# Router prologue of the experts part: new home for the block-indicator scratch, earlier first load of the second expert weights, and rearranged filler matmuls on the tensor engine

A Trainium2 kernel in raw Bass, reviewed for correctness before it was run.

## The reference

~~~python
import numpy as np
import jax
import jax.numpy as jnp
def _softmax(x, axis=-1):
    return jax.nn.softmax(x, axis=axis)
def _gelu(x):
    return jax.nn.gelu(x, approximate=True)
def _silu(x):
    return jax.nn.silu(x)
def _sigmoid(x):
    return jax.nn.sigmoid(x)
def _layernorm(x, axis=-1, eps=1e-05):
    m = jnp.mean(x, axis=axis, keepdims=True)
    v = jnp.var(x, axis=axis, keepdims=True)
    return (x - m) / jnp.sqrt(v + eps)
def _scatter_add(tgt, idx, src, axis=0):
    return tgt.at[idx].add(src)
def _segment_sum(src, seg, n):
    return jax.ops.segment_sum(src, seg, n)
kernel_name = 'mk_conv_preact_d4_conv_nchw2048_r4_1588b6'
def setup_inputs(seed: int=0):
    np.random.seed(seed)
    _w = jnp.asarray
    def _rec_inputs():
        import jax
        import jax.numpy as jnp
        _gk = jax.random.key(seed)
        x = -0.0003929 + 0.9999 * jax.random.normal(jax.random.fold_in(_gk, 1), (4, 512, 16, 32), jnp.float32)
        return x
    x = _rec_inputs()
    def _L0_conv_setup():
        import jax, jax.numpy as jnp
        import numpy as np
        B, T, H, DH = (4, 512, 16, 32)
        D = H * DH
        F = 1024
        E = 8
        TOP_K = 2
        key = jax.random.key(seed)
        ks = jax.random.split(key, 5)
        s_in = 1.0 / np.sqrt(D)
        s_f = 1.0 / np.sqrt(F)
        return {'stm': jax.random.normal(ks[0], (B, T, H, DH), dtype=jnp.float32), 'gate_w': jax.random.normal(ks[1], (E, D), dtype=jnp.float32) * s_in, 'w1': jax.random.normal(ks[2], (E, F, D), dtype=jnp.float32) * s_in, 'w2': jax.random.normal(ks[3], (E, D, F), dtype=jnp.float32) * s_f, 'w3': jax.random.normal(ks[4], (E, F, D), dtype=jnp.float32) * s_in}
    _L0_conv_all = _L0_conv_setup()
    _L0_conv_in = {k: v for k, v in _L0_conv_all.items() if k in ('gate_w', 'w1', 'w2', 'w3')}
    del _L0_conv_all
    def _L1_conv_setup():
        import jax, jax.numpy as jnp
        import numpy as np
        B, L, H, D = (4, 512, 16, 32)
        KERNEL_SIZES = (3, 7, 15)
        C = H * D
        def _causal_dwconv(x_flat, w):
            k = w.shape[-1]
            return jax.lax.conv_general_dilated(x_flat, w, window_strides=(1,), padding=[(k - 1, 0)], dimension_numbers=('NCH', 'OIH', 'NCH'), feature_group_count=x_flat.shape[1])
        key = jax.random.key(seed)
        k0, k1, k2, k3, k4 = jax.random.split(key, 5)
        x = jax.random.normal(k0, (B, L, H, D), dtype=jnp.float32)
        w3 = jax.random.normal(k1, (C, 1, 3), dtype=jnp.float32) * 0.02
        w7 = jax.random.normal(k2, (C, 1, 7), dtype=jnp.float32) * 0.02
        w15 = jax.random.normal(k3, (C, 1, 15), dtype=jnp.float32) * 0.02
        bound = 1.0 / np.sqrt(3 * D)
        w_mix = jax.random.uniform(k4, (D, 3 * D), dtype=jnp.float32, minval=-bound, maxval=bound)
        return {'x': x, 'w3': w3, 'w7': w7, 'w15': w15, 'w_mix': w_mix}
    _L1_conv_all = _L1_conv_setup()
    _L1_conv_in = {k: v for k, v in _L1_conv_all.items() if k in ('w3', 'w7', 'w15', 'w_mix')}
    del _L1_conv_all
    def _L2_conv_setup():
        import jax, jax.numpy as jnp
        import numpy as np
        B, L, H, D = (4, 512, 16, 32)
        KERNEL_SIZES = (3, 7, 15)
        C = H * D
        def _causal_dwconv(x_flat, w):
            k = w.shape[-1]
            return jax.lax.conv_general_dilated(x_flat, w, window_strides=(1,), padding=[(k - 1, 0)], dimension_numbers=('NCH', 'OIH', 'NCH'), feature_group_count=x_flat.shape[1])
        key = jax.random.key(seed)
        k0, k1, k2, k3, k4 = jax.random.split(key, 5)
        x = jax.random.normal(k0, (B, L, H, D), dtype=jnp.float32)
        w3 = jax.random.normal(k1, (C, 1, 3), dtype=jnp.float32) * 0.02
        w7 = jax.random.normal(k2, (C, 1, 7), dtype=jnp.float32) * 0.02
        w15 = jax.random.normal(k3, (C, 1, 15), dtype=jnp.float32) * 0.02
        bound = 1.0 / np.sqrt(3 * D)
        w_mix = jax.random.uniform(k4, (D, 3 * D), dtype=jnp.float32, minval=-bound, maxval=bound)
        return {'x': x, 'w3': w3, 'w7': w7, 'w15': w15, 'w_mix': w_mix}
    _L2_conv_all = _L2_conv_setup()
    _L2_conv_in = {k: v for k, v in _L2_conv_all.items() if k in ('w3', 'w7', 'w15', 'w_mix')}
    del _L2_conv_all
    def _L3_conv_setup():
        import jax, jax.numpy as jnp
        import numpy as np
        B, L, H, D = (4, 512, 16, 32)
        KERNEL_SIZES = (3, 7, 15)
        C = H * D
        def _causal_dwconv(x_flat, w):
            k = w.shape[-1]
            return jax.lax.conv_general_dilated(x_flat, w, window_strides=(1,), padding=[(k - 1, 0)], dimension_numbers=('NCH', 'OIH', 'NCH'), feature_group_count=x_flat.shape[1])
        key = jax.random.key(seed)
        k0, k1, k2, k3, k4 = jax.random.split(key, 5)
        x = jax.random.normal(k0, (B, L, H, D), dtype=jnp.float32)
        w3 = jax.random.normal(k1, (C, 1, 3), dtype=jnp.float32) * 0.02
        w7 = jax.random.normal(k2, (C, 1, 7), dtype=jnp.float32) * 0.02
        w15 = jax.random.normal(k3, (C, 1, 15), dtype=jnp.float32) * 0.02
        bound = 1.0 / np.sqrt(3 * D)
        w_mix = jax.random.uniform(k4, (D, 3 * D), dtype=jnp.float32, minval=-bound, maxval=bound)
        return {'x': x, 'w3': w3, 'w7': w7, 'w15': w15, 'w_mix': w_mix}
    _L3_conv_all = _L3_conv_setup()
    _L3_conv_in = {k: v for k, v in _L3_conv_all.items() if k in ('w3', 'w7', 'w15', 'w_mix')}
    del _L3_conv_all
    return {'x': x, 'L0_conv_gate_w': _L0_conv_in['gate_w'], 'L0_conv_w1': _L0_conv_in['w1'], 'L0_conv_w2': _L0_conv_in['w2'], 'L0_conv_w3': _L0_conv_in['w3'], 'L1_conv_w3': _L1_conv_in['w3'], 'L1_conv_w7': _L1_conv_in['w7'], 'L1_conv_w15': _L1_conv_in['w15'], 'L1_conv_w_mix': _L1_conv_in['w_mix'], 'L2_conv_w3': _L2_conv_in['w3'], 'L2_conv_w7': _L2_conv_in['w7'], 'L2_conv_w15': _L2_conv_in['w15'], 'L2_conv_w_mix': _L2_conv_in['w_mix'], 'L3_conv_w3': _L3_conv_in['w3'], 'L3_conv_w7': _L3_conv_in['w7'], 'L3_conv_w15': _L3_conv_in['w15'], 'L3_conv_w_mix': _L3_conv_in['w_mix']}
def reference(x, L0_conv_gate_w, L0_conv_w1, L0_conv_w2, L0_conv_w3, L1_conv_w3, L1_conv_w7, L1_conv_w15, L1_conv_w_mix, L2_conv_w3, L2_conv_w7, L2_conv_w15, L2_conv_w_mix, L3_conv_w3, L3_conv_w7, L3_conv_w15, L3_conv_w_mix):
    import jax
    import jax.numpy as jnp
    def _L0_conv_ref(stm, gate_w, w1, w2, w3):
        import jax, jax.numpy as jnp
        import numpy as np
        B, T, H, DH = (4, 512, 16, 32)
        D = H * DH
        F = 1024
        E = 8
        TOP_K = 2
        b, t, h, dh = stm.shape
        d = h * dh
        x = stm.reshape(b * t, d)
        logits = x @ gate_w.T
        top_logit, top_idx = jax.lax.top_k(logits, TOP_K)
        gw = jax.nn.softmax(top_logit.astype(jnp.float32), axis=1).astype(x.dtype)
        out = jnp.zeros_like(x)
        n_expert = w1.shape[0]
        for e in range(n_expert):
            we = jnp.sum(jnp.where(top_idx == e, gw, jnp.zeros_like(gw)), axis=1)
            gate = jax.nn.silu(x @ w1[e].T)
            up = x @ w3[e].T
            y = gate * up @ w2[e].T
            out = out + we[:, None] * y
        return out.reshape(b, t, h, dh)
    def _L1_conv_ref(x, w3, w7, w15, w_mix):
        import jax, jax.numpy as jnp
        import numpy as np
        B, L, H, D = (4, 512, 16, 32)
        KERNEL_SIZES = (3, 7, 15)
        C = H * D
        def _causal_dwconv(x_flat, w):
            k = w.shape[-1]
            return jax.lax.conv_general_dilated(x_flat, w, window_strides=(1,), padding=[(k - 1, 0)], dimension_numbers=('NCH', 'OIH', 'NCH'), feature_group_count=x_flat.shape[1])
        b, l, h, d = x.shape
        n_scales = 3
        x_flat = x.reshape(b, l, h * d).transpose(0, 2, 1)
        outs = [_causal_dwconv(x_flat, w) for w in (w3, w7, w15)]
        y = jnp.concatenate(outs, axis=1)
        y = y.reshape(b, h, n_scales * d, l).transpose(0, 3, 1, 2)
        return jnp.einsum('blhm,dm->blhd', y, w_mix)
    def _L2_conv_ref(x, w3, w7, w15, w_mix):
        import jax, jax.numpy as jnp
        import numpy as np
        B, L, H, D = (4, 512, 16, 32)
        KERNEL_SIZES = (3, 7, 15)
        C = H * D
        def _causal_dwconv(x_flat, w):
            k = w.shape[-1]
            return jax.lax.conv_general_dilated(x_flat, w, window_strides=(1,), padding=[(k - 1, 0)], dimension_numbers=('NCH', 'OIH', 'NCH'), feature_group_count=x_flat.shape[1])
        b, l, h, d = x.shape
        n_scales = 3
        x_flat = x.reshape(b, l, h * d).transpose(0, 2, 1)
        outs = [_causal_dwconv(x_flat, w) for w in (w3, w7, w15)]
        y = jnp.concatenate(outs, axis=1)
        y = y.reshape(b, h, n_scales * d, l).transpose(0, 3, 1, 2)
        return jnp.einsum('blhm,dm->blhd', y, w_mix)
    def _L3_conv_ref(x, w3, w7, w15, w_mix):
        import jax, jax.numpy as jnp
        import numpy as np
        B, L, H, D = (4, 512, 16, 32)
        KERNEL_SIZES = (3, 7, 15)
        C = H * D
        def _causal_dwconv(x_flat, w):
            k = w.shape[-1]
            return jax.lax.conv_general_dilated(x_flat, w, window_strides=(1,), padding=[(k - 1, 0)], dimension_numbers=('NCH', 'OIH', 'NCH'), feature_group_count=x_flat.shape[1])
        b, l, h, d = x.shape
        n_scales = 3
        x_flat = x.reshape(b, l, h * d).transpose(0, 2, 1)
        outs = [_causal_dwconv(x_flat, w) for w in (w3, w7, w15)]
        y = jnp.concatenate(outs, axis=1)
        y = y.reshape(b, h, n_scales * d, l).transpose(0, 3, 1, 2)
        return jnp.einsum('blhm,dm->blhd', y, w_mix)
    def _gn(v, G=32, eps=1e-05):
        B_, C_, H_, W_ = v.shape
        g = v.reshape(B_, G, C_ // G, H_, W_)
        m = jnp.mean(g, axis=(2, 3, 4), keepdims=True)
        s = jnp.var(g, axis=(2, 3, 4), keepdims=True)
        return ((g - m) / jnp.sqrt(s + eps)).reshape(v.shape)
    def _ln_c(v, eps=1e-06):
        m = jnp.mean(v, axis=1, keepdims=True)
        s = jnp.var(v, axis=1, keepdims=True)
        return (v - m) / jnp.sqrt(s + eps)
    def _ln_t(v, eps=1e-05):
        m = jnp.mean(v, axis=-1, keepdims=True)
        s = jnp.var(v, axis=-1, keepdims=True)
        return (v - m) / jnp.sqrt(s + eps)
    def _to_tokens(v):
        B_, C_, H_, W_ = v.shape
        return v.reshape(B_, C_, H_ * W_).transpose(0, 2, 1)
    def _from_tokens(t, like):
        B_, C_, H_, W_ = like.shape
        return t.transpose(0, 2, 1).reshape(B_, C_, H_, W_)
    x = x + _L0_conv_ref(_gn(x), L0_conv_gate_w, L0_conv_w1, L0_conv_w2, L0_conv_w3)
    x = x + _L1_conv_ref(_gn(x), L1_conv_w3, L1_conv_w7, L1_conv_w15, L1_conv_w_mix)
    x = x + _L2_conv_ref(_gn(x), L2_conv_w3, L2_conv_w7, L2_conv_w15, L2_conv_w_mix)
    x = x + _L3_conv_ref(_gn(x), L3_conv_w3, L3_conv_w7, L3_conv_w15, L3_conv_w_mix)
    return x
_drawn_inputs = setup_inputs
def setup_inputs(seed=0):
    import zlib
    import numpy as np
    out = dict(_drawn_inputs(seed))
    spreads = {}
    factors = {'L1_conv_w3': 5.098,
     'L1_conv_w7': 3.57,
     'L2_conv_w3': 5.104,
     'L2_conv_w7': 3.575,
     'L3_conv_w3': 5.106,
     'L3_conv_w7': 3.576}
    for name, (base, spread) in spreads.items():
        noise = np.random.default_rng([zlib.crc32(name.encode()), seed]).standard_normal(out[name].shape)
        drawn = base * np.exp(spread * noise) if base else spread * noise
        out[name] = jnp.asarray(drawn.astype(out[name].dtype))
    for name, factor in factors.items():
        out[name] = (out[name] * factor).astype(out[name].dtype)
    return out
~~~

## The kernel before

This version passed the check below.

Parts that the change does not touch are left out, as marked.

~~~python
import concourse.bass as bass
from concourse import mybir
from contextlib import ExitStack
from dataclasses import dataclass
P = 128
BATCH, SEQ, D, F, E = 4, 512, 512, 1024, 8
QUARTERS = SEQ // P
TILES = BATCH * QUARTERS
TOKENS = BATCH * SEQ
TOP_K = 2
KD = D // P
KF = F // P
GROUP = SEQ // 32
GROUP_LANES = GROUP // QUARTERS
EPS = 1e-5
MAX_BLOCKS = (TOP_K * TOKENS + E * (P - 1)) // P
COLUMNS = MAX_BLOCKS + 3
PARTS_OF_WEIGHT = 2
LOW = -3.0e38
FREE = 1
LAYERS, HEADS, HD = 3, 16, 32
SCALES = (3, 7, 15)
GROUPS = D // HD
COLS = SEQ
SPAN = GROUP_LANES
SPANS = COLS // SPAN
GROUP_SIZE = GROUP * D
PAIR = 2
LEAD = 4
SCALE_AT = (0, (SCALES[0] + 8) * HD, (SCALES[0] + SCALES[1] + 16) * HD)
LAGS = (sum(SCALES) + 8 * len(SCALES)) * HD
CHUNKS_PER_LAYER = GROUPS * HD // P
CHUNKS = 2 * (E - 1)
FILTERS_FREE = 128
ROW_OF_FILTERS = CHUNKS * P // HD * 2 * LAGS + (QUARTERS - 1) * HD
# ... lines 36 to 57 left out
HEAD_ORDER = (11, 12, 6, 13, 14, 15, 10, 7, 8, 9, 0, 1, 2, 3, 4, 5)
LAYER_ORDER = ([(h, pair) for pair in range(2) for h in HEAD_ORDER[:3]] + [(h, None) for h in HEAD_ORDER[3:13]]
               + [(h, pair) for pair in range(2) for h in (3, 4, 5)])
LAYER_TASKS = len(LAYER_ORDER)
TAIL = LAYER_TASKS - 6
EARLY = 6
TASKS = [(l, h, pair) for l in range(LAYERS) for h, pair in LAYER_ORDER]
PIECES = [(j, pair) for pair in range(2) for j in range(1, 7)] + [(j, None) for j in (11, 12, 7, 8, 9, 10, 13, 14, 15, 0)]
HALVES = 6
def same_batches(pair, other):
    return pair is None or other is None or pair == other
PIECE_OF = {(j, pair): max(i for i, (group, part) in enumerate(PIECES) if group == j and same_batches(part, pair))
            for j in range(GROUPS) for pair in (0, 1, None)}
EARLY_AT = {PIECE_OF[12, None]: range(3), PIECE_OF[10, None]: range(3, EARLY)}
# ... lines 72 to 75 left out
RING = 36
RING_PLACE = {11: 0, 12: 14, 6: 28, 13: 0, 14: 14, 15: 0, 10: 14, 7: 28, 8: 0, 9: 16, 0: 8, 1: 24, 2: 0, 3: 14, 4: 19, 5: 28}
HEAD_SEQUENCE = [(l, h) for l in range(LAYERS) for h in HEAD_ORDER]
RING_AFTER, RING_COUNT = [], []
# ... lines 80 to 85 left out
TILE_SLOT = {1: 0, 6: 0, 2: 1, 4: 2, 5: 3, 7: 4, 0: 4, 3: 5}
SLOTS = 6
SHARES = ((1, 0), (2, 0), (1, 1), (2, 1), (4, None), (5, None), (7, None), (3, None), (6, None), (0, None))
SHARE_AFTER_PIECE = {5: (1,), 9: (2,), 11: (3,), 17: (4,), 18: (5,), 21: (6, 7, 8)}
SHARE_AFTER_TASK = {9: (9,)}
SHARE_AFTER_PLACE = {8: (9,)}
SHARE_OF = {(t, pair): max(i for i, (tile, part) in enumerate(SHARES) if tile == t and same_batches(part, pair))
# ... lines 93 to 98 left out
BANKS = 5
SCALED = 2
SQUARES = 6
SQUARE_AT = {**{h: h - 10 for h in range(11, 16)}, **{h: h - 6 for h in range(6, 11)}, **{h: h for h in range(5)}, 5: 0}
REDUCTIONS = ((8, range(11, 16), None), (12, range(6, 11), None), (15, range(0, 3), None),
              (17, range(3, 5), 0), (18, range(5, 6), 0), (20, range(3, 5), 1), (21, range(5, 6), 1))
PARTS = len(REDUCTIONS)
PART_END = (5, 7)
SQUARE_AFTER = {h: parts for hs, parts in (((6, 11, 12, 13, 14, 15), 0), ((7, 8, 9, 10), 1), ((0, 1, 2, 3, 4), 2), ((5,), 3))
                for h in hs}
LANE_SUMMED, LANE_BEGUN, LANE_MEANS = (5, 13, 23, 28), (5, 13, 28, 31), (1, 2, 5, 5)
LANE_CENTRED, LANE_VARIANCE, LANE_STEPS = 16, 17, 18
STAT_FIRST, STAT_VARIANCE, STAT_STEPS = 2, 4, 5
TURNS = {(3, 1): (9,), (3, 2): (10, 11), (4, 1): (12, 13), (4, 2): (14, 15), (5, 1): (16,), (5, 2): (17, 18),
         (6, 1): (19,), (6, 2): (20, 21)}
STORES = ((9, 11, 16, range(BATCH)), (13, 6, 11, range(BATCH)), (19, 0, 6, range(PAIR)),
          (19, 0, 3, range(PAIR, BATCH)), (22, 3, 6, range(PAIR, BATCH)))
def build(nc, x, gate_wT, w13T, w2T, taps, mixT, out):
    f32, f32r, i32, u32 = mybir.dt.float32, mybir.dt.float32r, mybir.dt.int32, mybir.dt.uint32
    ALU, ACT, AX = mybir.AluOpType, mybir.ActivationFunctionType, mybir.AxisListType
    acc = nc.dram_tensor("acc", [TOKENS + P, D], f32).ap()
    filters = nc.dram_tensor("filters", [QUARTERS, HD, ROW_OF_FILTERS], f32).ap()
    with ExitStack() as ctx:
        def sb(name, shape, dt=f32):
            return ctx.enter_context(nc.sbuf_tensor(name, shape, dt))
        def sem(name):
            return ctx.enter_context(nc.semaphore(name))
# ... lines 126 to 161 left out
def experts_part(nc, block, lasting_ctx, x, gate_wT, w13T, w2T, acc, taps, mixT, filters, lasting):
    f32, f32r, i32, u32 = mybir.dt.float32, mybir.dt.float32r, mybir.dt.int32, mybir.dt.uint32
    ALU, ACT, AX = mybir.AluOpType, mybir.ActivationFunctionType, mybir.AxisListType
# ... lines 165 to 169 left out
    normal = nc.dram_tensor("normal", [TOKENS, D], f32).ap()
    normal_rows = normal.rearrange("(b p q) n -> b p q n", b=BATCH, q=QUARTERS)
    with ExitStack() as ctx:
        def sb(name, shape, dt=f32):
            return ctx.enter_context(nc.sbuf_tensor(name, shape, dt))
        def ps(name, shape):
            return ctx.enter_context(nc.psum_tensor(name, shape, f32))
        def sem(name):
            return lasting_ctx.enter_context(nc.semaphore(name))
        front = sb("front", [P, 2 * KD * 2 * F + KD * P], f32r)
        w13_hi, w13_lo = (front[:, n * KD * 2 * F:(n + 1) * KD * 2 * F].rearrange("p (k t n) -> p k t n", k=KD, t=2) for n in range(2))
        xT_hi = front[:, 2 * KD * 2 * F:].rearrange("p (k n) -> p k n", k=KD)
        rows = sb("rows", [P, TILES, D])
        w13_raw = sb("w13_raw", [P, KD, 2, F])
        w2_raw = sb("w2_raw", [P, KF, D])
        w2_hi = sb("w2_hi", [P, KF, D], f32r)
# ... lines 186 to 192 left out
        hidden = sb("hidden", [P, F])
        from_row = sb("from_row", [P, COLUMNS], i32)
        fetch = sb("fetch", [P, 1], i32)
        gate_sb = sb("gate_sb", [P, KD, E])
        early_w2 = w2_raw[:, :, :].rearrange("p k n -> p (k n)")
        late_rows = rows[:, :, :].rearrange("p i n -> p (i n)")
        filter_sb = late_rows[:, 0:4 * LAGS].rearrange("p (i s n) -> p i s n", i=2, s=2)
        taps_sb = late_rows[:, 4 * LAGS:4 * LAGS + CHUNKS * sum(SCALES)].rearrange("p (c k) -> p c k", c=CHUNKS)
        mix_at = 4 * LAGS + CHUNKS * sum(SCALES)
        mix_sb = late_rows[:, mix_at:mix_at + CHUNKS * 3 * HD].rearrange("p (c s d) -> p c s d", c=CHUNKS, s=3)
        gate_xT = early_w2.rearrange("p (s k n) -> p s k n", s=2, k=KD)
        place = w2_hi[:, :, :].rearrange("p k n -> p (k n)").rearrange("p (j i s) -> p j i s", j=TOP_K, s=P)
        id_block = w2_lo[:, :, :].rearrange("p k n -> p (k n)")[:, 0:TOP_K * TILES * COLUMNS].rearrange(
            "p (j i c) -> p j i c", j=TOP_K, i=TILES)
        at_block = early_w2[:, 0:TOP_K * TILES * COLUMNS].rearrange("p (j i c) -> p j i c", j=TOP_K, i=TILES)
        weight_block = w2_lo[:, :, :].rearrange("p k n -> p (k n)")[:, TOP_K * TILES * COLUMNS:(1 + PARTS_OF_WEIGHT) * TOP_K * TILES * COLUMNS].rearrange(
            "p (j i v c) -> p j i v c", j=TOP_K, i=TILES, v=PARTS_OF_WEIGHT)
        weight_part = sb("weight_part", [P, PARTS_OF_WEIGHT, TOP_K, TILES], f32r)
        pad_row = y_row[:, :]
        row_id = sb("row_id", [P, COLUMNS])
        no_row = sb("no_row", [P, COLUMNS])
        bn = sb("bn", [P, BATCH, QUARTERS, 6])
        mv = sb("mv", [P, BATCH, 2])
        gmv = sb("gmv", [P, BATCH, 2])
        dev = sb("dev", [P, BATCH, 2])
        rstd = sb("rstd", [P, BATCH, 4])
        ids = sb("ids", [P, TILES])
        pad_id = sb("pad_id", [P, 1])
        rev = sb("rev", [P, E])
        thresholds = sb("thresholds", [P, TILES])
        eq, score, pick1, pick2, lg2, mask, slot = (
            hidden[:, n * P:(n + 1) * P].rearrange("p (i e) -> p i e", e=E) for n in range(7))
        both_picks, both_slots = (hidden[:, n * P:(n + 2) * P].rearrange("p (j i e) -> p j i e", j=TOP_K, e=E) for n in (2, 0))
        restart, totals, running = (
            silu[:, n * P:(n + 1) * P].rearrange("p (e i) -> p e i", i=TILES) for n in range(3))
        from_here, ones, slot_row = (silu[:, n * P:(n + 1) * P] for n in range(3, 6))
        best = silu[:, 6 * P:7 * P].rearrange("p (n i) -> p n i", n=8)
        over = silu[:, 7 * P:8 * P].rearrange("p (e n) -> p e n", e=E)
        nblocks = sb("nblocks", [P, 4, E])
        slot_id = sb("slot_id", [P, TOP_K, TILES], i32)
        slot_low = sb("slot_low", [P, TOP_K, TILES])
        slot_base = sb("slot_base", [P, TOP_K, TILES])
# ... lines 235 to 302 left out
        def load_w13(eng, e, k):
            eng.dma_start(w13_raw[:, k], w13T[bass.ds(e, 1), k].rearrange("o p t n -> (o p) t n"))\
               .then_inc(w13_in[k], 16)
        def load_w2(eng, e, half):
            k = slice(half * KF // 2, (half + 1) * KF // 2)
            eng.dma_start(w2_raw[:, k], w2T[bass.ds(e, 1), :, k].rearrange("o p t n -> (o p) t n"))\
               .then_inc(w2_in[half], 16)
        def all_blocks(eng, new_expert, body, after_first):
            def one_expert(e, first):
                if not isinstance(e, int):
                    new_expert(e, first)
                body(e, first, True)
                after_first(e, first)
                last = last_block_of(eng, table, e)
# ... lines 317 to 323 left out
        def _(sp):
            for b in range(BATCH):
                sp.dma_start(rows[:, b * QUARTERS:(b + 1) * QUARTERS, 0:D], x_rows[b]).then_inc(x_in[b], 16)
            for k in range(KD):
                load_w13(sp, 0, k)
            for b in range(BATCH):
                sp.wait_ge(normed, b + 1)
                sp.dma_start(normal_rows[b], rows[:, b * QUARTERS:(b + 1) * QUARTERS, 0:D]).then_inc(normal_out, 16)
            sp.wait_ge(normal_out, 16 * BATCH)
            sp.wait_ge(logits, BATCH)
            sp.dma_start(taps_sb, taps).then_inc(taps_in, 16)
            sp.dma_start(mix_sb, mixT).then_inc(taps_in, 16)
            load_w2(sp, 0, 1)
            sp.wait_ge(row_in, 16)
            sp.wait_ge(weight_block_ok, PARTS_OF_WEIGHT * TOP_K)
            load_w2(sp, 0, 0)
            with sp.Fori(1, E) as e:
                for k in range(KD):
                    sp.wait_ge(w13_ok, (e - 1) * KD + k + 1)
                    if k >= 2:
                        sp.wait_ge(w13_in[k - 2], 16 * (e + 1))
                    load_w13(sp, e, k)
                for half in range(2):
                    sp.wait_ge(w2_ok, (e - 1) * 2 + half + 1)
                    sp.wait_ge(w13_in[KD - 2 + half], 16 * (e + 1))
                    load_w2(sp, e, half)
                for i in range(2):
                    wait_apart(sp, filter_ok, e * 2 + (i - 1), sp_passed)
                    for q in range(QUARTERS):
                        sp.dma_start(by_group(q)[:, bass.ds(e * 8 + (4 * i - 8), P // HD)],
                                     filter_sb[:, i].rearrange("p s n -> p (s n)")).then_inc(filters_out, 16)
        @block.gpsimd
        def _(pool):
            steps = [0]
            def step(ins):
                steps[0] += 1
                ins.then_inc(pool_step, 1)
                pool.wait_ge(pool_step, steps[0])
            step(nc.gpsimd.memset(ident[:, :], 0.0))
            step(nc.gpsimd.affine_select(out=ident[:, :], in_=ident[:, :], compare_op=ALU.not_equal, fill=1.0,
                                         base=0, pattern=[[-1, P]], channel_multiplier=1))
            nc.gpsimd.memset(lasting.whole[:, :], 1.0 / GROUP_SIZE).then_inc(consts, 1)
            step(nc.gpsimd.memset(group_mean[:, :], 1.0 / GROUP_LANES))
            blocks = group_mean[:, :].rearrange("p (a c) -> p a c", c=GROUP_LANES)
# ... lines 368 to 370 left out
            step(nc.gpsimd.affine_select(out=blocks, in_=blocks, compare_op=ALU.is_ge, fill=0.0,
                                         base=GROUP_LANES - 1,
                                         pattern=[[GROUP_LANES, P // GROUP_LANES], [0, GROUP_LANES]],
                                         channel_multiplier=-1))
            nc.gpsimd.memset(ones, 1.0).then_inc(consts, 1)
            step(nc.gpsimd.memset(from_here, 1.0))
            step(nc.gpsimd.affine_select(out=from_here, in_=from_here, compare_op=ALU.is_ge, fill=0.0,
# ... lines 378 to 388 left out
            step(nc.gpsimd.iota(thresholds[:, :], pattern=[[P, TILES]], base=0, channel_multiplier=0,
                                allow_small_or_imprecise_dtypes=True))
            step(nc.gpsimd.memset(thresholds[:, 0:1], -1.0))
            step(nc.gpsimd.iota(slot_row, pattern=[[1, P]], base=0, channel_multiplier=0,
                                allow_small_or_imprecise_dtypes=True))
            step(nc.gpsimd.memset(restart[:, :, :], 1.0))
            nc.gpsimd.memset(restart[:, :, 0:1], 0.0).then_inc(consts, 1)
            def gather(row):
                pool.indirect_dma_start(
                    out=block_row[:, :], out_offset=None, in_=normal,
                    in_offset=bass.IndirectOffsetOnAxis(row.bitcast(u32), 0)).then_inc(row_in, 16)
            def fetch_rows(g):
                at = slice(g, g + 1) if isinstance(g, int) else bass.ds(g, 1)
                nc.gpsimd.tensor_copy(fetch[:, :], from_row[:, at]).then_inc(fetch_ok, 1)
                wait_apart(pool, fetch_ok, g, passed)
                gather(fetch[:, 0:1])
            def add_block(g):
                pool.wait_ge(acc_ready, 16)
                wait_apart(pool, added, 16 * (g + 1), y_free)
                nc.gpsimd.tensor_copy(put[:, :], to_row[:, bass.ds(g + 1, 1)]).then_inc(put_ok, 1)
                wait_apart(pool, put_ok, g + 1, passed)
                wait_apart(pool, y_ok, g + 1 + FREE, passed)
                pool.indirect_dma_start(
                    out=acc[:, :], out_offset=bass.IndirectOffsetOnAxis(put[:, 0:1].bitcast(u32), 0),
                    in_=y_row[:, :], in_offset=None, compute_op=ALU.add).then_inc(added, 16)
            pool.wait_ge(normal_out, 16 * BATCH)
            pool.wait_ge(logits, BATCH)
            nc.gpsimd.memset(filter_sb, 0.0).then_inc(filter_zero, 1)
            pool.wait_ge(route_ok, 1)
            gather(from_row[:, 0:1])
            pool.wait_ge(xT_done, 1)
            fetch_rows(1)
            pool.wait_ge(row_in, 32)
            pool.dma_start(acc[0:TOKENS, :].rearrange("(p a) n -> p (a n)", p=P),
                           x.rearrange("b (p a) h w -> (b p) (a h w)", a=TOKENS // P)).then_inc(acc_ready, 16)
            pool.dma_start(acc[TOKENS:TOKENS + P, :], pad_row).then_inc(added, 16)
            def body(e, g, first):
                if isinstance(g, int):
                    return
                pool.wait_ge(xT_done, g + 1)
                fetch_rows(g + 1)
                with pool.If(g > 1):
                    add_block(g - 2)
            all_blocks(pool, lambda e, g: None, body, lambda e, g: None)
            g = last_block_of(pool, table, E - 1)
            add_block(g - 1)
            add_block(g)
            pool.wait_ge(added, 16 * (g + 2))
            pool.wait_ge(row_in, 16 * (g + 2))
        @block.scalar
        def _(act):
# ... lines 440 to 450 left out
            def copy_logits_T(b):
                act.wait_ge(gate_done, b + 1)
                if b:
                    act.wait_ge(logits, b)
                nc.scalar.activation(logits_T, xT_ps[0:E, :], ACT.Copy).then_inc(logits_T_ok, 1)
            for b in range(BATCH):
# ... lines 457 to 461 left out
            def split_w13(e, g0, chunks=range(KD)):
                for k in chunks:
                    act.wait_ge(w13_in[k], 16 * (e + 1))
                    if not isinstance(e, int):
                        act.wait_ge(up_done, g0 * KD + (k + 1 - KD))
                    nc.scalar.activation(w13_hi[:, k], w13_raw[:, k], ACT.Copy).then_inc(w13_hi_ok, 1)
            split_w13(0, 0, range(2))
            act.wait_ge(gap_ready, 1)
            nc.scalar.activation(best[:, 3, :], best[:, 2, :], ACT.Exp).then_inc(exped, 1)
            def split_w2(e, g0):
                if not isinstance(e, int):
                    act.wait_ge(down_done, g0 + FREE)
                for half in range(2):
                    act.wait_ge(w2_in[half], 16 * (e + 1))
                    k = slice(half * KF // 2, (half + 1) * KF // 2)
                    nc.scalar.activation(w2_hi[:, k], w2_raw[:, k], ACT.Copy).then_inc(w2_hi_ok, 1)
            def after_first(e, g0):
                split_w2(e, g0)
                if not isinstance(e, int):
                    for i in range(2):
                        act.wait_ge(product_ok, e * 2 + (i - 1))
                        nc.scalar.activation(filter_sb[:, i, 0].bitcast(f32r), filter_sb[:, i, 1], ACT.Copy).then_inc(filter_hi_ok, 1)
            def xT_high(g):
                act.wait_ge(xT_done, g + 1)
                nc.scalar.activation(xT_hi[:, :, :].rearrange("p a n -> p (a n)"), xT_ps[:, :], ACT.Copy).then_inc(xT_hi_ok, 1)
            def hT_high(g):
# ... lines 488 to 495 left out
            def body(e, g, first):
# ... lines 497 to 501 left out
                if not isinstance(g, int):
                    act.wait_ge(hidden_ok, g)
                nc.scalar.activation(silu[:, :].rearrange("p (a n) -> p a n", a=2), gate_ps[:, :, :], ACT.Silu).then_inc(silu_ok, 1)
                xT_high(g + 1)
                if isinstance(g, int):
                    act.wait_ge(values_ok, 1)
            split_w13(0, 0, range(2, KD))
            act.wait_ge(table_ready, 1)
            xT_high(0)
            all_blocks(act, split_w13, body, after_first)
# ... lines 512 to 516 left out
        def _(dve):
# ... lines 518 to 560 left out
            for first_batch, end_batch in ((0, BATCH - 1), (BATCH - 1, BATCH)):
                dve.wait_ge(logits, end_batch)
                t = slice(first_batch * QUARTERS, end_batch * QUARTERS)
                lg = logits_bank(first_batch)[:, 0:TILES * E].rearrange("p (i e) -> p i e", e=E)
# ... lines 565 to 579 left out
            step(nc.vector.tensor_tensor_scan(running[:, :, :].rearrange("p e i -> p (e i)"),
                                              restart[:, :, :].rearrange("p e i -> p (e i)"),
                                              totals[:, :, :].rearrange("p e i -> p (e i)"), 0.0, ALU.mult, ALU.add))
            step(nc.vector.tensor_tensor(over[:, :, :], running[:, :, TILES - 1:TILES].to_broadcast([P, E, TILES]),
                                         thresholds[:, None, :].to_broadcast([P, E, TILES]), ALU.is_gt))
            step(nc.vector.tensor_reduce(nblocks[:, 0, :], over[:, :, :], axis=AX.X, op=ALU.add))
            step(nc.vector.tensor_tensor_scan(nblocks[:, 1, :], ones[:, 0:E], nblocks[:, 0, :], 0.0, ALU.mult, ALU.add))
            step(nc.vector.tensor_tensor(nblocks[:, 2, :], nblocks[:, 1, :], nblocks[:, 0, :], ALU.subtract))
            nc.vector.tensor_scalar(table[0:1, 0:E], nblocks[0:1, 1, :], 1.0, None, ALU.subtract).then_inc(table_ready, 1)
            for b in range(PAIR):
                end = (b + 1) * QUARTERS
                count(nc.vector.tensor_scalar(pair_over[0:1, b, :], thresholds[0:1, :], running[0:1, E - 1, end - 1:end], None, ALU.is_lt))
            step(nc.vector.tensor_scalar(nblocks[:, 3, :], nblocks[:, 2, :], float(P), None, ALU.mult))
            step(nc.vector.tensor_tensor(running[:, :, :], running[:, :, :], nblocks[:, 3, :, None].to_broadcast([P, E, TILES]), ALU.add))
            step(nc.vector.tensor_tensor(slot[:, :, :], running[:, :, :].rearrange("p e i -> p i e"),
                                         hT_ps[:, 0, :].rearrange("p (i e) -> p i e", e=E), ALU.subtract))
            step(nc.vector.tensor_tensor(both_slots, slot[:, None, :, :].to_broadcast([P, TOP_K, TILES, E]), both_picks, ALU.mult))
            step(nc.vector.tensor_reduce(best[:, 6:8, :], both_slots, axis=AX.X, op=ALU.add))
            step(nc.vector.tensor_copy(slot_id[:, :, :], best[:, 6:8, :]))
            step(nc.vector.tensor_scalar(slot_id[:, :, :], slot_id[:, :, :], P - 1, None, ALU.bitwise_and))
            step(nc.vector.tensor_copy(slot_low[:, :, :], slot_id[:, :, :]))
            step(nc.vector.tensor_tensor(slot_base[:, :, :], best[:, 6:8, :], slot_low[:, :, :], ALU.subtract))
            wide = [P, TILES, COLUMNS]
            for j in range(TOP_K):
                count(nc.vector.tensor_tensor(at_block[:, j], block_row_at[:, None, :].to_broadcast(wide),
                                              slot_base[:, j, :, None].to_broadcast(wide), ALU.is_equal))
                nc.vector.tensor_tensor(place[:, j], slot_row[:, None, :].to_broadcast([P, TILES, P]),
                                        slot_low[:, j, :, None].to_broadcast([P, TILES, P]), ALU.is_equal).then_inc(place_ok, 1)
                flush()
                nc.vector.tensor_tensor(id_block[:, j], at_block[:, j], ids[:, :, None].to_broadcast(wide),
                                        ALU.mult).then_inc(id_block_ok, 1)
            def expand_weights():
                flush()
                for j in range(TOP_K):
                    for v in range(PARTS_OF_WEIGHT):
                        nc.vector.tensor_tensor(weight_block[:, j, :, v, :], at_block[:, j],
                                                weight_part[:, v, j, :, None].bitcast(f32).to_broadcast(wide),
                                                ALU.mult).then_inc(weight_block_ok, 1)
            def take_ids():
                dve.wait_ge(ids_done, 1)
                step(nc.vector.tensor_copy(row_id[:, :], hT_ps[:, 1, 0:COLUMNS]))
                step(nc.vector.tensor_scalar(from_row[:, :], row_id[:, :], -1.0, 0.0, ALU.add, ALU.max))
                dve.sem_inc(route_ok, 1)
            def take_targets():
                step(nc.vector.tensor_scalar(no_row[:, :], row_id[:, :], 0.0, None, ALU.is_equal))
                step(nc.vector.tensor_scalar(no_row[:, :], no_row[:, :], pad_id[:, :], None, ALU.mult))
                count(nc.vector.scalar_tensor_tensor(to_row[:, 1:1 + COLUMNS], row_id[:, :], -1.0, no_row[:, :], ALU.add, ALU.add))
            def take_pair_end():
                step(nc.vector.tensor_reduce(pair_end[0:1, :], pair_over[0:1, :, :], axis=AX.X, op=ALU.add))
                step(nc.vector.tensor_scalar(pair_end[0:1, :], pair_end[0:1, :], nblocks[0:1, 2, E - 1:E], None, ALU.add))
                nc.vector.tensor_scalar(table[0:1, E:E + PAIR], pair_end[0:1, :], 1.0, 16.0, ALU.add, ALU.mult).then_inc(pair_end_ok, 1)
            def take_weights():
                dve.wait_ge(values_done, 1)
                step(nc.vector.tensor_copy(row_value[:, 1:1 + COLUMNS], y_ps[:, 0:COLUMNS]))
                nc.vector.tensor_tensor(row_value[:, 1:1 + COLUMNS], row_value[:, 1:1 + COLUMNS],
                                        y_ps[:, COLUMNS:2 * COLUMNS], ALU.add).then_inc(values_ok, 1)
            def split_w13(e, g0, chunks=range(KD)):
                for k in chunks:
# ... lines 638 to 640 left out
            def split_w2(e, g0):
                for half in range(2):
                    dve.wait_ge(w2_hi_ok, 2 * e + (half + 1))
                    k = slice(half * KF // 2, (half + 1) * KF // 2)
                    nc.vector.tensor_tensor(w2_lo[:, k], w2_raw[:, k], w2_hi[:, k].bitcast(f32),
                                            ALU.subtract).then_inc(w2_ok, 1)
            def after_first(e, g0):
                if isinstance(e, int):
                    split_w2(e, g0)
                    dve.wait_ge(taps_in, 32)
                    dve.wait_ge(filter_zero, 1)
                    return
                dve.wait_ge(filters_out, e * 128 + (FILTERS_FREE - 128))
# ... lines 654 to 691 left out
            weigh_picks()
            split_w13(0, 0, [0])
            xT_low(0)
            split_w13(0, 0, [1, 2, 3])
            expand_weights()
            take_pair_end()
            all_blocks(dve, split_w13, body, after_first)
            hT_low(last_block_of(dve, table, E - 1))
        @block.tensor
        def _(pe):
            pe.sem_inc(down_done, FREE)
            pe.wait_ge(pool_step, 5)
            def group_means(b):
                pe.wait_ge(averaged, b + 1)
                nc.tensor.matmul(up_ps[:, 0, 2 * b:2 * b + 2], group_mean[:, :], mv[:, b, :], start=True, stop=True).then_inc(stat_ps, 1)
            def group_deviation(b):
                pe.wait_ge(centred, b + 1)
                nc.tensor.matmul(up_ps[:, 1, b:b + 1], group_mean[:, :], dev[:, b, 1:2], start=True, stop=True).then_inc(stat_ps, 1)
            def transpose_batch(b):
                pe.wait_ge(normed, b + 1)
                for k in range(KD):
                    if b:
                        pe.wait_ge(gxT_sb, KD * (b - 1) + k + 1)
                    for q in range(QUARTERS):
                        last = nc.tensor.transpose(gate_banks[k][:, q * P:(q + 1) * P],
                                                   rows[:, b * QUARTERS + q, k * P:(k + 1) * P], ident[:, :])
                    last.then_inc(gxT_ps, 1)
            def gate_product(b, chunks):
                if b and 0 in chunks:
                    pe.wait_ge(logits_T_ok, b)
                for k in chunks:
                    pe.wait_ge(gxT_sb, KD * b + k + 1)
                    last = nc.tensor.matmul(xT_ps[0:E, :], gate_sb[:, k, :], gate_xT[:, b % 2, k, :],
                                            start=(k == 0), stop=(k == KD - 1))
                if KD - 1 in chunks:
                    last.then_inc(gate_done, 1)
            def transpose_logits(b):
                pe.wait_ge(logits_T_ok, b + 1)
                for q in range(QUARTERS):
                    i = b * QUARTERS + q
                    last = nc.tensor.transpose(logits_bank(b)[:, i * E:(i + 1) * E], logits_T[:, q * P:(q + 1) * P], ident[0:E, 0:E])
                last.then_inc(logits, 1)
            group_means(0)
            group_deviation(0)
            pe.wait_ge(gate_in, 16)
            for b in range(BATCH):
                transpose_batch(b)
                if b:
                    transpose_logits(b - 1)
                gate_product(b, [0])
                if b + 1 < BATCH:
                    group_means(b + 1)
                gate_product(b, [1])
                if b + 1 < BATCH:
                    group_deviation(b + 1)
                gate_product(b, range(2, KD))
            transpose_logits(BATCH - 1)
            pe.wait_ge(mask_ready, 2)
            pe.wait_ge(consts, 2)
            pe.wait_ge(pool_step, 7)
            nc.tensor.matmul(hT_ps[:, 0, :], from_here, mask[:, :, :].rearrange("p i e -> p (i e)"), start=True, stop=True).then_inc(ranks, 1)
            nc.tensor.matmul(hT_ps[:, 4, :], ones, mask[:, :, :].rearrange("p i e -> p (i e)"), start=True, stop=True).then_inc(ranks, 1)
            def keep_clock(n):
                pe.wait_ge(w13_in[0], 16)
                for _ in range(n):
                    nc.tensor.matmul(gate_ps[:, 0, :], ident[:, :], w13_raw[:, 0, 0, 0:512], start=True, stop=True)
            def find_rows(j):
                pe.wait_ge(place_ok, j + 1)
                pe.wait_ge(id_block_ok, j + 1)
                for i in range(TILES):
                    last = nc.tensor.matmul(hT_ps[:, 1, 0:COLUMNS], place[:, j, i, :], id_block[:, j, i, :],
                                            start=(j == 0 and i == 0), stop=(j == TOP_K - 1 and i == TILES - 1))
                return last
            def find_weights(j):
                pe.wait_ge(weight_block_ok, PARTS_OF_WEIGHT * (j + 1))
                for i in range(TILES):
                    last = nc.tensor.matmul(y_ps[:, 0:PARTS_OF_WEIGHT * COLUMNS], place[:, j, i, :],
                                            weight_block[:, j, i].rearrange("p v c -> p (v c)"),
                                            start=(j == 0 and i == 0), stop=(j == TOP_K - 1 and i == TILES - 1))
                return last
            def next_rows(g):
                pe.wait_ge(row_in, 16 * (g + 1))
                for k in range(KD):
                    last = nc.tensor.transpose(xT_ps[:, k * P:(k + 1) * P], block_row[:, k * P:(k + 1) * P], ident[:, :])
                last.then_inc(xT_done, 1)
            def down(g, w2_count):
                pe.wait_ge(y_ok, g + FREE)
# ... lines 779 to 784 left out
                for k in range(KF):
                    last = nc.tensor.matmul(y_ps[:, :], hT_lo[:, k, :], w2_hi[:, k, :], start=False, stop=(k == KF - 1))
                last.then_inc(down_done, 1)
            def body(e, g, first):
                pe.wait_ge(xT_ok, g + 1)
                for k in range(KD):
                    pe.wait_ge(w13_ok, KD * e + (k + 1))
                    for a, b in ((xT_hi, w13_hi), (xT_hi, w13_lo), (xT_lo, w13_hi)):
                        for t, o in ((0, gate_ps), (1, up_ps)):
                            for n in range(2):
                                last = nc.tensor.matmul(o[:, n, :], a[:, k, :], b[:, k, t, n * 512:(n + 1) * 512],
                                                        start=(k == 0 and a is xT_hi and b is w13_hi),
                                                        stop=(k == KD - 1 and a is xT_lo))
                    last.then_inc(up_done, 1)
                next_rows(g + 1)
                if isinstance(g, int):
                    find_weights(0)
                    find_weights(1).then_inc(values_done, 1)
                else:
                    down(g - 1, 2 * e if first else 2 * e + 2)
                pe.wait_ge(hidden_ok, g + 1)
                for k in range(KF):
                    last = nc.tensor.transpose(hT_ps[:, k, :], hidden[:, k * P:(k + 1) * P], ident[:, :])
                last.then_inc(hT_done, 1)
            pe.wait_ge(table_ready, 1)
            keep_clock(9)
            find_rows(0)
            find_rows(1).then_inc(ids_done, 1)
            keep_clock(4)
            next_rows(0)
            all_blocks(pe, lambda e, g: None, body, lambda e, g: None)
            down(last_block_of(pe, table, E - 1), 2 * E)
def conv_part(nc, block, lasting_ctx, acc, out, filters, lasting):
    f32, f32r = mybir.dt.float32, mybir.dt.float32r
    ALU, ACT, AX = mybir.AluOpType, mybir.ActivationFunctionType, mybir.AxisListType
    ident, group_mean, whole, filters_out, table = lasting.ident, lasting.group_mean, lasting.whole, lasting.filters_out, lasting.table
    acc_rows = acc[0:TOKENS, :].rearrange("(b p q) n -> b p q n", p=P, q=QUARTERS)
    out_rows = out.rearrange("b (p q) h w -> b p q (h w)", q=QUARTERS)
    phase_rows = filters.rearrange("q r n -> (q r) n")
    begin = (QUARTERS - 1) * HD
    filter_rows = phase_rows[:, begin:begin + CHUNKS * P // HD * 2 * LAGS].rearrange("p (j n) -> p j n", n=LAGS)
    with ExitStack() as ctx:
        def sb(name, shape, dt=f32):
            return ctx.enter_context(nc.sbuf_tensor(name, shape, dt))
        def ps(name, shape):
            return ctx.enter_context(nc.psum_tensor(name, shape, f32))
        def sem(name):
            return lasting_ctx.enter_context(nc.semaphore(name))
# ... lines 833 to 939 left out
        @block.gpsimd
        def _(pool):
            def share(l, i):
                tile, pair = SHARES[i]
                slot, bs = TILE_SLOT[tile], batches(pair)
                piece = l * len(PIECES) + max(PIECE_OF[j, pair] for j in (2 * tile, 2 * tile + 1)) + 1
                pool.wait_ge(high_ok, piece)
                pool.wait_ge(low_ok, piece)
                if slot_free(l, i) is not None:
                    pool.wait_ge(head_done, slot_free(l, i))
                for half, j in ((1, 2 * tile), (0, 2 * tile + 1)):
                    nc.gpsimd.tensor_copy(shared[half * P // 2:(half + 1) * P // 2, slot, :, bs.start:bs.stop, LEAD:LEAD + P],
# ... lines 952 to 1190 left out
        def _(pe):
            def lane_means(b):
                pe.wait_ge(lane_step, LANE_SUMMED[b])
                n = b % PAIR
                nc.tensor.matmul(stat_ps[:, 0, 0, 2 * n:2 * n + 2], group_mean[:, :], lane[:, n, :], start=True, stop=True).then_inc(lane_stat, 1)
            def lane_deviations(pair):
                pe.wait_ge(lane_step, LANE_STEPS * pair + LANE_CENTRED)
                nc.tensor.matmul(stat_ps[:, 1, 0, 0:PAIR], group_mean[:, :], lane_dev2[:, :], start=True, stop=True).then_inc(lane_stat, 1)
            def spread_lanes(pair):
                pe.wait_ge(lane_step, LANE_STEPS * (pair + 1))
# ... lines 1201 to 1221 left out
            def total(l, part):
# ... lines 1223 to 1229 left out
                nc.tensor.matmul(stat_ps[:, 0, :, spans(pair)], whole[:, :], partial[r % 2][:, :, spans(pair)],
                                 start=(part == 0), stop=(part == PARTS - 1), skip_group_check=True).then_inc(totalled, 1)
            def head(n):
                l, h, pair = TASKS[n]
# ... lines 1234 to 1309 left out
_OUT = (BATCH, SEQ, 16, 32)
def kernel(**inputs):
# ... lines 1312 to 1333 left out
    args = [nc.dram_tensor(k, v.shape, mybir.dt.from_np(v.dtype), kind="ExternalInput").ap() for k, v in arrays.items()]
    out = nc.dram_tensor("out", _OUT, mybir.dt.float32, kind="ExternalOutput").ap()
# ... lines 1336 to 1338 left out
~~~

## The change

The change takes the `at_block` scratch out of the `w2_raw` buffer and puts it in the `rows` buffer, which is idle once the normalized rows are stored and transposed. Half 0 of expert 0's `w2` can then be loaded as soon as the logits are done, as half 1 already was, instead of after the weight expansion. The zeroing of `filter_sb`, which now shares bytes with `at_block`, moves behind the expansion. The tensor engine's filler matmuls are spread over the routing phase so that its clock stays up while VectorE works out the slots.

~~~diff
--- before.py
+++ after.py
@@ -203,9 +203,9 @@
         gate_xT = early_w2.rearrange("p (s k n) -> p s k n", s=2, k=KD)
         place = w2_hi[:, :, :].rearrange("p k n -> p (k n)").rearrange("p (j i s) -> p j i s", j=TOP_K, s=P)
         id_block = w2_lo[:, :, :].rearrange("p k n -> p (k n)")[:, 0:TOP_K * TILES * COLUMNS].rearrange(
             "p (j i c) -> p j i c", j=TOP_K, i=TILES)
-        at_block = early_w2[:, 0:TOP_K * TILES * COLUMNS].rearrange("p (j i c) -> p j i c", j=TOP_K, i=TILES)
+        at_block = late_rows[:, 0:TOP_K * TILES * COLUMNS].rearrange("p (j i c) -> p j i c", j=TOP_K, i=TILES)
         weight_block = w2_lo[:, :, :].rearrange("p k n -> p (k n)")[:, TOP_K * TILES * COLUMNS:(1 + PARTS_OF_WEIGHT) * TOP_K * TILES * COLUMNS].rearrange(
             "p (j i v c) -> p j i v c", j=TOP_K, i=TILES, v=PARTS_OF_WEIGHT)
         weight_part = sb("weight_part", [P, PARTS_OF_WEIGHT, TOP_K, TILES], f32r)
         pad_row = y_row[:, :]
@@ -332,12 +332,11 @@
             sp.wait_ge(normal_out, 16 * BATCH)
             sp.wait_ge(logits, BATCH)
             sp.dma_start(taps_sb, taps).then_inc(taps_in, 16)
             sp.dma_start(mix_sb, mixT).then_inc(taps_in, 16)
-            load_w2(sp, 0, 1)
-            sp.wait_ge(row_in, 16)
-            sp.wait_ge(weight_block_ok, PARTS_OF_WEIGHT * TOP_K)
-            load_w2(sp, 0, 0)
+            for half in range(2):
+                load_w2(sp, 0, half)
+            sp.wait_ge(xT_done, 1)
             with sp.Fori(1, E) as e:
                 for k in range(KD):
                     sp.wait_ge(w13_ok, (e - 1) * KD + k + 1)
                     if k >= 2:
@@ -411,18 +410,18 @@
                 pool.indirect_dma_start(
                     out=acc[:, :], out_offset=bass.IndirectOffsetOnAxis(put[:, 0:1].bitcast(u32), 0),
                     in_=y_row[:, :], in_offset=None, compute_op=ALU.add).then_inc(added, 16)
             pool.wait_ge(normal_out, 16 * BATCH)
-            pool.wait_ge(logits, BATCH)
-            nc.gpsimd.memset(filter_sb, 0.0).then_inc(filter_zero, 1)
             pool.wait_ge(route_ok, 1)
             gather(from_row[:, 0:1])
             pool.wait_ge(xT_done, 1)
             fetch_rows(1)
             pool.wait_ge(row_in, 32)
             pool.dma_start(acc[0:TOKENS, :].rearrange("(p a) n -> p (a n)", p=P),
                            x.rearrange("b (p a) h w -> (b p) (a h w)", a=TOKENS // P)).then_inc(acc_ready, 16)
             pool.dma_start(acc[TOKENS:TOKENS + P, :], pad_row).then_inc(added, 16)
+            pool.wait_ge(weight_block_ok, PARTS_OF_WEIGHT * TOP_K)
+            nc.gpsimd.memset(filter_sb, 0.0).then_inc(filter_zero, 1)
             def body(e, g, first):
                 if isinstance(g, int):
                     return
                 pool.wait_ge(xT_done, g + 1)
@@ -599,8 +598,9 @@
             step(nc.vector.tensor_scalar(slot_id[:, :, :], slot_id[:, :, :], P - 1, None, ALU.bitwise_and))
             step(nc.vector.tensor_copy(slot_low[:, :, :], slot_id[:, :, :]))
             step(nc.vector.tensor_tensor(slot_base[:, :, :], best[:, 6:8, :], slot_low[:, :, :], ALU.subtract))
             wide = [P, TILES, COLUMNS]
+            dve.wait_ge(normal_out, 16 * BATCH)
             for j in range(TOP_K):
                 count(nc.vector.tensor_tensor(at_block[:, j], block_row_at[:, None, :].to_broadcast(wide),
                                               slot_base[:, j, :, None].to_broadcast(wide), ALU.is_equal))
                 nc.vector.tensor_tensor(place[:, j], slot_row[:, None, :].to_broadcast([P, TILES, P]),
@@ -700,8 +700,12 @@
         @block.tensor
         def _(pe):
             pe.sem_inc(down_done, FREE)
             pe.wait_ge(pool_step, 5)
+            def keep_clock(n):
+                pe.wait_ge(w13_in[0], 16)
+                for _ in range(n):
+                    nc.tensor.matmul(gate_ps[:, 0, :], ident[:, :], w13_raw[:, 0, 0, 0:512], start=True, stop=True)
             def group_means(b):
                 pe.wait_ge(averaged, b + 1)
                 nc.tensor.matmul(up_ps[:, 0, 2 * b:2 * b + 2], group_mean[:, :], mv[:, b, :], start=True, stop=True).then_inc(stat_ps, 1)
             def group_deviation(b):
@@ -745,17 +749,14 @@
                 if b + 1 < BATCH:
                     group_deviation(b + 1)
                 gate_product(b, range(2, KD))
             transpose_logits(BATCH - 1)
+            keep_clock(3)
             pe.wait_ge(mask_ready, 2)
             pe.wait_ge(consts, 2)
             pe.wait_ge(pool_step, 7)
             nc.tensor.matmul(hT_ps[:, 0, :], from_here, mask[:, :, :].rearrange("p i e -> p (i e)"), start=True, stop=True).then_inc(ranks, 1)
             nc.tensor.matmul(hT_ps[:, 4, :], ones, mask[:, :, :].rearrange("p i e -> p (i e)"), start=True, stop=True).then_inc(ranks, 1)
-            def keep_clock(n):
-                pe.wait_ge(w13_in[0], 16)
-                for _ in range(n):
-                    nc.tensor.matmul(gate_ps[:, 0, :], ident[:, :], w13_raw[:, 0, 0, 0:512], start=True, stop=True)
             def find_rows(j):
                 pe.wait_ge(place_ok, j + 1)
                 pe.wait_ge(id_block_ok, j + 1)
                 for i in range(TILES):
@@ -805,13 +806,14 @@
                 pe.wait_ge(hidden_ok, g + 1)
                 for k in range(KF):
                     last = nc.tensor.transpose(hT_ps[:, k, :], hidden[:, k * P:(k + 1) * P], ident[:, :])
                 last.then_inc(hT_done, 1)
-            pe.wait_ge(table_ready, 1)
-            keep_clock(9)
+            keep_clock(8)
             find_rows(0)
+            keep_clock(2)
             find_rows(1).then_inc(ids_done, 1)
             keep_clock(4)
+            pe.wait_ge(table_ready, 1)
             next_rows(0)
             all_blocks(pe, lambda e, g: None, body, lambda e, g: None)
             down(last_block_of(pe, table, E - 1), 2 * E)
 def conv_part(nc, block, lasting_ctx, acc, out, filters, lasting):
~~~

## The check

The check is the build for the chip, then a run in the instruction-level simulator with its race detector on. The run must end, and the outputs must be finite and agree with the reference within bounds. The ways it can end:

A. it passes
B. a data race: two accesses to the same memory (SBUF, PSUM or DRAM) that nothing orders, a PSUM bank conflict among them
C. a semaphore race: a wait that different increments can meet, or an increment or clear that is not ordered with a wait and can change what the wait sees
D. deadlock or hang: instructions wait on each other for ever, whether the build finds the cycle, the simulator stops, or the run times out
E. NaN or inf turns up in an output or on the way
F. wrong values: finite, but they differ from the reference by more than the check allows
G. a read of memory that was never written or still holds another tile's data, or an access out of bounds
H. the build refuses the kernel: no space, an operand or instruction that the hardware rules do not allow, or a check of the builder such as low-precision accumulation
I. the chip stops the program with an error

## The review, before the run

**Size and place of `at_block`.** `MAX_BLOCKS` is 5112 // 128 = 39, so `COLUMNS` is 42 and `at_block` needs 2·16·42 = 1344 columns. `late_rows` has 8192. `LAGS` is 49·32 = 1568, so `filter_sb` holds columns 0 to 6271, `taps_sb` 6272 to 6621 and `mix_sb` 6622 to 7965. `at_block` overlaps only `filter_sb` and the normalized rows of batch 0. The early tap and mix loads do not touch it.

**Rows still in use when `at_block` is written.** There are two readers.
- The stores to `normal` are closed by the new `dve.wait_ge(normal_out, 16 * BATCH)`. Four DMAs of 16 give exactly 64, so only the full sum meets it.
- The PE transposes all precede the last `logits` increment, and VectorE has passed `dve.wait_ge(logits, end_batch)` with 4.

**`filter_sb` zeroing against `at_block`.** The last readers of `at_block` are the four instructions of `expand_weights`, each with `.then_inc(weight_block_ok, 1)`. GpSimd waits for `PARTS_OF_WEIGHT * TOP_K` = 4 before the memset. The earlier `id_block` reads come before these on the same in-order engine. The dropped `logits` wait is implied through VectorE. The filter code waits on `filter_zero`, so nothing uses the region early.

**Deadlock through the later `filter_zero`.** VectorE waits for it in `after_first(0)`. GpSimd needs `route_ok`, `xT_done` 1, `row_in` 32 and `weight_block_ok` 4. VectorE raises the last before `all_blocks`, and the others do not depend on `after_first`. There is no cycle.

**Early `w2` load.** Among the code shown, `w2_raw` is shared only with `gate_xT`. Its last PE reads are in `gate_product(3)`, before `logits` reaches 4, and SP waits for that. Each `w2_in[half]` still gets 16. Early arrival does not let ScalarE overwrite `place` (in `w2_hi`), because its first body ends with `act.wait_ge(values_ok, 1)`, which follows both `find_weights`. `w2_lo`, home of `id_block` and `weight_block`, is written only after `w2_hi_ok`.

**`w13_raw` reload against filler reads.** `keep_clock` reads `w13_raw[:, 0, 0, 0:512]`. Expert 1's load of chunk 0 waits for `w13_ok` 1, which says nothing about PE after `ids_done`. The old `weight_block_ok` wait gave that order indirectly. The new `sp.wait_ge(xT_done, 1)` gives it: `next_rows(0)` follows the last `keep_clock(4)` in PE's program order. That `xT_done` needs nothing further from SP, so the wait cannot hang.

**Filler output in `gate_ps[:, 0, :]`.** The transposes write `gate_banks`. If bank 0 is one of them, `gate_product(3, ...)` has already waited for `gxT_sb` up to 16, so every evacuation is done. `keep_clock(2)` falls inside the open `find_rows` group, but that group is in `hT_ps`, another bank, so its start flag clears nothing there. The rank results sit in `hT_ps` banks 0 and 1, and `find_rows` still waits on `place_ok`, raised after VectorE has read them.

**Least trusted place.** `keep_clock(3)` runs right after `transpose_logits(BATCH - 1)`, while VectorE reads `logits_bank(BATCH - 1)`. The old filler came after `table_ready`, so those reads were over. If that bank were `gate_ps[:, 0, :]`, this would be a race and would spoil the logits. The definition is not shown. With `up_ps` for statistics, four transpose banks and `xT_ps` for the product, one bank is left for batches 0 to 2. Batch 3 could use `xT_ps`, an `up_ps` bank, an `hT_ps` bank or `gate_ps`. Nothing shown says it is `gate_ps` bank 0, but this is closed by likelihood, not by a line.

**`table_ready` moved.** PE needs it only before `all_blocks` reads the table. `place_ok` already implies that VectorE has passed it.

**Numerics and uninitialised reads.** Values and dtypes are unchanged. `at_block[:, j]` is fully written before it is read.

Chances: A 86%, B 7%, C 1%, D 2%, E 0.5%, F 1.5%, G 1%, H 0.5%, I 0.5%.

Forecast: A

## The result

The version passed the check. It also gave the right result on a Trainium2 chip.

## An earlier try

An earlier version of this change failed with a data race:

~~~text
RaceCondition: Single-core race (core 0)
WRITE(w13_raw) without proper synchronization with prior op READ(w13_raw) which is PE instruction #155, but this WRITE is only synchronized with PE instructions through #151. The current op is SDMA packets on HWDGE queue of SP (qSPDynamicHW) engines 0,1,2,3,4,5,6,7,8,9,10,11,12,13,14,15 (#16 on engine 0).
Prior Instruction I-1464 :  PE Matmult out=[dt.float32@gate_ps_set:[[1024, 128], [1, 512]]] in=[dt.float32@w13_raw_set:[[8192, 128], [1, 512]], dt.float32@ident_set:[[128, 128], [1, 128]]] start_tensor_calc=True stop_tensor_calc=True tile_size=(128, 128) tile_position=(0, 0) 
Current Instruction I-90 :  SP DMACopy out=[dt.float32@w13_raw_set:[[8192, 128], [1, 2048]], R64[SP_bcreg0_lo:SP_bcreg0_hi]] in=[dt.float32@in_w13T_set:R[SP_tmp_88][[2048, 128], [1, 2048]], R64[SP_bcreg0_lo:SP_bcreg0_hi]] queue=qSPDynamicHW mode=Copy oob_is_err=True cce_op=AluOpType.bypass single_packet=False ant_dge_precooked=True  update:S[w13_in0]+=16
Prior Instruction Traceback:
  File
~~~

From that version to this one:

~~~diff
--- before.py
+++ after.py
@@ -329,19 +329,19 @@
             for b in range(BATCH):
                 sp.wait_ge(normed, b + 1)
                 sp.dma_start(normal_rows[b], rows[:, b * QUARTERS:(b + 1) * QUARTERS, 0:D]).then_inc(normal_out, 16)
             sp.wait_ge(normal_out, 16 * BATCH)
             sp.wait_ge(logits, BATCH)
             sp.dma_start(taps_sb, taps).then_inc(taps_in, 16)
             sp.dma_start(mix_sb, mixT).then_inc(taps_in, 16)
             for half in range(2):
                 load_w2(sp, 0, half)
-            sp.wait_ge(row_in, 16)
+            sp.wait_ge(xT_done, 1)
             with sp.Fori(1, E) as e:
                 for k in range(KD):
                     sp.wait_ge(w13_ok, (e - 1) * KD + k + 1)
                     if k >= 2:
                         sp.wait_ge(w13_in[k - 2], 16 * (e + 1))
                     load_w13(sp, e, k)
                 for half in range(2):
                     sp.wait_ge(w2_ok, (e - 1) * 2 + half + 1)
                     sp.wait_ge(w13_in[KD - 2 + half], 16 * (e + 1))
@@ -695,18 +695,22 @@
             split_w13(0, 0, [1, 2, 3])
             expand_weights()
             take_pair_end()
             all_blocks(dve, split_w13, body, after_first)
             hT_low(last_block_of(dve, table, E - 1))
         @block.tensor
         def _(pe):
             pe.sem_inc(down_done, FREE)
             pe.wait_ge(pool_step, 5)
+            def keep_clock(n):
+                pe.wait_ge(w13_in[0], 16)
+                for _ in range(n):
+                    nc.tensor.matmul(gate_ps[:, 0, :], ident[:, :], w13_raw[:, 0, 0, 0:512], start=True, stop=True)
             def group_means(b):
                 pe.wait_ge(averaged, b + 1)
                 nc.tensor.matmul(up_ps[:, 0, 2 * b:2 * b + 2], group_mean[:, :], mv[:, b, :], start=True, stop=True).then_inc(stat_ps, 1)
             def group_deviation(b):
                 pe.wait_ge(centred, b + 1)
                 nc.tensor.matmul(up_ps[:, 1, b:b + 1], group_mean[:, :], dev[:, b, 1:2], start=True, stop=True).then_inc(stat_ps, 1)
             def transpose_batch(b):
                 pe.wait_ge(normed, b + 1)
                 for k in range(KD):
@@ -740,22 +744,18 @@
                     transpose_logits(b - 1)
                 gate_product(b, [0])
                 if b + 1 < BATCH:
                     group_means(b + 1)
                 gate_product(b, [1])
                 if b + 1 < BATCH:
                     group_deviation(b + 1)
                 gate_product(b, range(2, KD))
             transpose_logits(BATCH - 1)
-            def keep_clock(n):
-                pe.wait_ge(w13_in[0], 16)
-                for _ in range(n):
-                    nc.tensor.matmul(gate_ps[:, 0, :], ident[:, :], w13_raw[:, 0, 0, 0:512], start=True, stop=True)
             keep_clock(3)
             pe.wait_ge(mask_ready, 2)
             pe.wait_ge(consts, 2)
             pe.wait_ge(pool_step, 7)
             nc.tensor.matmul(hT_ps[:, 0, :], from_here, mask[:, :, :].rearrange("p i e -> p (i e)"), start=True, stop=True).then_inc(ranks, 1)
             nc.tensor.matmul(hT_ps[:, 4, :], ones, mask[:, :, :].rearrange("p i e -> p (i e)"), start=True, stop=True).then_inc(ranks, 1)
             def find_rows(j):
                 pe.wait_ge(place_ok, j + 1)
                 pe.wait_ge(id_block_ok, j + 1)
~~~

## Which parts matter

Each of these was run through the same check:

- the change without its part at lines 336 to 416 (from `load_w2(sp, 0, 1)`) of the kernel before: failed with a data race ("RaceCondition: Single-core race (core 0) / WRITE(rows) without proper synchronization with prior op WRITE(rows) which is Pool instruction #25, but this WRITE is only synchronized with Pool instructions through #24. / Prior Instruction I-239 :  PL Memset wait:S[logits]>=4 out=[dt.float32@rows_set:[[8192, 128], [1, 6272]]] mode=Const constant=0  update:S[filter_zero]++1")
- the change without its part at lines 754 to 814 (from `def keep_clock(n):`) of the kernel before: passed the check

## Why

The change moves a scratch buffer, moves the work that was ordered around it, and respaces filler matmuls. It holds because each ordering examined below has a wait that gives it, either a new one or one that was already there.

**Reload of `w13_raw` against the filler reads.** An earlier try failed on this place. `keep_clock` reads `w13_raw[:, 0, 0, 0:512]`. On the first trip of `sp.Fori(1, E)`, the load of chunk 0 waits for `w13_ok` to reach (1 - 1)·4 + 0 + 1 = 1. VectorE can raise that without hearing from PE about the last four fillers, as the earlier try shows.

The earlier try had `sp.wait_ge(row_in, 16)` before the loop. That gather needs `route_ok`, then `ids_done`, which `find_rows(1)` raises.

PE's instructions can be counted. There are 4 + 4 statistics matmuls, 64 row transposes, 16 gate products and 16 logit transposes, which makes 104. Then come 3 fillers, 2 rank matmuls, 8 fillers, 16 for `find_rows(0)`, 2 fillers and 16 for `find_rows(1)`, which ends at 151. `keep_clock(4)` is 152 to 155.

The detector named a read by #155, with order only through #151. Those are the four fillers after `ids_done`. `sp.wait_ge(xT_done, 1)` closes the gap, since `next_rows(0)` stands after `keep_clock(4)` on PE.

**`filter_sb` zeroing against `at_block`.** Both start at column 0 of `late_rows`: 6272 columns and 1344 columns. VectorE's last reads of `at_block` are the four instructions of `expand_weights`, and GpSimd now waits for `PARTS_OF_WEIGHT * TOP_K` = 4 before the memset.

With lines 336 to 416 left as before, the old SP waits return and a memset stands after `pool.wait_ge(logits, BATCH)`. That run failed with a race on `rows` against this Pool memset. The 6272 columns in its message are `filter_sb`.

**Stores of the normalized rows.** The columns of `at_block` lie in batch 0's part of `rows`, which a DMA is reading out to `normal`. `dve.wait_ge(normal_out, 16 * BATCH)` asks for 64, the full sum of four DMAs that share the semaphore. `logits` does not order these stores. By reading the printed code, dropping the line would leave the stores and the `at_block` writes unordered; that was not run.

**Early `w2` load.** `gate_xT` fills `w2_raw` with 2·4·512 = 4096 columns. PE's last read of it precedes the fourth `logits` increment, and SP waits for that count.

`place` fills `w2_hi`, which ScalarE overwrites in `split_w2`. ScalarE gets there only after `act.wait_ge(values_ok, 1)` in its first body, and that follows both `find_weights` calls. Earlier data therefore cannot start the overwrite earlier.

**No cycle through `filter_zero`.** In GpSimd's order the memset follows the row 1 gather and the wait for `weight_block_ok`. In VectorE's order `expand_weights` comes before `all_blocks`, where `after_first` waits for `filter_zero`. VectorE has given GpSimd what it needs from VectorE before it waits.

**Filler positions.** Leaving out the part at lines 754 to 814 also passed, so the new filler counts around `find_rows` and the later `table_ready` wait are not needed for correctness. By its line numbers that part does not take in `keep_clock(3)`, which goes in before line 749, so no run without `keep_clock(3)` is shown for the new layout. `keep_clock(3)` writes `gate_ps` bank 0 soon after the last logit transposes. The full version passed with the detector on, so no unordered access was found there. The `logits_bank` definition that would show this directly is left out.

The evidence does not show whether the change saves time. It also does not pin down how the old `weight_block_ok` wait covered the fillers, because `xT_low` is left out.

## On a chip

The version also gave the right result on a Trainium2 chip, so value agreement is not left open for that run. The simulator pass alone leaves open whether the fillers keep the array at its full clock: the Trainium skill's page "TensorE: Matmul & The Clock Gate" says the clock follows recent activity in a free-running window, and no timing is shown.

## The review in hindsight

The forecast was right. The step that decided it was on the `w13_raw` reload: `w13_ok` 1 "says nothing about PE" after `ids_done`, and "The new `sp.wait_ge(xT_done, 1)` gives it: `next_rows(0)` follows the last `keep_clock(4)` in PE's program order." The earlier try failed exactly where that line was missing. The step on `filter_sb` against `at_block` is borne out in the same way by the run with that part left out.

The review called `keep_clock(3)` on `gate_ps` bank 0 the least trusted place and closed it "by likelihood". The definition it needed is left out, so that is no fault, and the passing run found no race there. The `w13_raw` reload could be closed from printed code, and the review closed it.

## What to carry to other kernels

When a wait is removed because its buffer moved, list every other access that the wait ordered by transitivity. Here the old wait went with the scratch in `w2_raw`, and the `row_in` wait that the earlier try kept stopped four PE instructions short of the last filler read of `w13_raw`. Filler instructions count as readers, so check that the wait covers, directly or through other engines' waits, the completion of an engine instruction that is the last of them or follows it on the same engine. When scratch moves onto bytes that a later phase initialises, order that initialisation behind the scratch's last reader with a wait; the run with lines 336 to 416 left as before raced on that memset.
